# A change to a kernel

A Trainium2 kernel in Tile. Each change is traced through the code before it is run; then its result is given, and at the end why.

## The inputs

From the reference program:

~~~python
kernel_name = 'mk_conv_seq_d2_conv_nhwc64_547b87'
~~~

The reference program's inputs, by name, type and shape:

~~~text
x: float32 [8, 32, 32, 64]
L0_conv_W_curv: float32 [64, 64]
L0_conv_b_curv: float32 [64]
L0_conv_fn_gamma: float32 [64]
L0_conv_fn_beta: float32 [64]
L0_conv_W_det: float32 [64, 64]
L0_conv_b_det: float32 [64]
L0_conv_dw1: float32 [3, 3, 1, 64]
L0_conv_dw2: float32 [3, 3, 1, 64]
L0_conv_bn_gamma: float32 [64]
L0_conv_bn_beta: float32 [64]
L0_conv_W_coeff: float32 [128, 4]
L0_conv_b_coeff: float32 [4]
L0_conv_generators: float32 [4, 64, 64]
L0_conv_W_geo: float32 [384, 64]
L0_conv_b_geo: float32 [64]
L0_conv_W_hol: float32 [3, 64]
L0_conv_b_hol: float32 [64]
L0_conv_W_gate: float32 [64, 64]
L0_conv_b_gate: float32 [64]
L0_conv_layer_scale: float32 [64]
L1_conv_W_curv: float32 [64, 64]
L1_conv_b_curv: float32 [64]
L1_conv_fn_gamma: float32 [64]
L1_conv_fn_beta: float32 [64]
L1_conv_W_det: float32 [64, 64]
L1_conv_b_det: float32 [64]
L1_conv_dw1: float32 [3, 3, 1, 64]
L1_conv_dw2: float32 [3, 3, 1, 64]
L1_conv_bn_gamma: float32 [64]
L1_conv_bn_beta: float32 [64]
L1_conv_W_coeff: float32 [128, 4]
L1_conv_b_coeff: float32 [4]
L1_conv_generators: float32 [4, 64, 64]
L1_conv_W_geo: float32 [384, 64]
L1_conv_b_geo: float32 [64]
L1_conv_W_hol: float32 [3, 64]
L1_conv_b_hol: float32 [64]
L1_conv_W_gate: float32 [64, 64]
L1_conv_b_gate: float32 [64]
L1_conv_layer_scale: float32 [64]
~~~

## The kernel

This version passes the check below. Parts that the changes do not touch are left out, as marked.

~~~python
from contextlib import ExitStack, contextmanager
from itertools import islice
import concourse.bass as bass
import concourse.tile as tile
from concourse import mybir
from concourse._compat import with_exitstack
F32 = mybir.dt.float32
AF = mybir.ActivationFunctionType
ALU = mybir.AluOpType
B, HH, WW, D = 8, 32, 32, 64
S = HH * WW
NB = B // 2
CH = 512
G = 4
SHIFTS = (1, 2, 4)
EPS = 1e-6
P = 128
NW = 341
O1, O2, O3, O4 = 1, 5, 21, 85
VP = NW + 4
VW = NW + 16
S_D, S_3, S_I, S_2, A_4, A_D, A_3, A_1 = 128, 136, 160, 161, 177, 289, 297, 337
N_S, N_A = A_4, NW - S_2
A_REST = NW - 64
G_3R, G_2, G_3, G_I, G_1, G_H, G_F = 0, 24, 40, 80, 81, 85, 213
G_SHORT = (G_2, G_H + 8, G_H + 16)
M_GEO, M_GEOR, M_GN, M_GT, M_END = 6, 12, 15, 19, 23
NRAW = M_END * 64 + 8
B_CURV, B_DET, B_R, B_GATE, B_GEO, B_G, B_END = 0, 1, 2, 5, 6, 10, 14
(V_BCURV, V_GAMMA, V_BETA, V_BDET, V_BR, V_BNG, V_BNB, V_BGEO, V_BHOL, V_BGATE, V_LS, V_WH0) = (
    0, 1, 2, 3, 4, 7, 8, 9, 10, 11, 12, 13)
V_DW1, V_DW2, V_END = 14, 23, 32
C_ID, C_CEN, C_SEL, C_MV, C_MC, C_IDH, C_END = 0, 128, 256, 768, 770, 772, 804
K_MV, K_MC, K_IDH, K_END = 256, 258, 260, 292
SMALL = 9
HURRY = (6, 7)
PAIRS = (1, 3, 5)
ORDER = """
load:0 words:0 prep:0 stat:0 norm:0 coef:0 geo:0 cv1:0 cv2:0 v0:0 u0:0 u1:0 u2:0 u3:0 tr0:0 v1:0 tr1:0 gram:0 addg:0 fin:0 load:1 stat:1 norm:1 coef:1 geo:1 v0:1 u0:1 u1:1 u2:1 tr0:1 v1:1 tr1:1 gram:1 addg:1 load:2 stat:2 norm:2 coef:2 geo:2 cv1:2 cv2:2 u3:1 fin:1 v0:2 u0:2 u1:2 u2:2 u3:2 tr0:2 v1:2 tr1:2 gram:2 addg:2 fin:2 load:3 stat:3 norm:3 coef:3 geo:3 v0:3 u0:3 u1:3 u2:3 tr0:3 v1:3 tr1:3 gram:3 addg:3 stat:4 norm:4 coef:4 geo:4 cv1:4 cv2:4 u3:3 fin:3 v0:4 u0:4 u1:4 u2:4 u3:4 tr0:4 v1:4 tr1:4 fin:4 stat:5 norm:5 coef:5 geo:5 v0:5 u0:5 u1:5 u2:5 tr0:5 v1:5 tr1:5 stat:6 norm:6 coef:6 geo:6 cv1:6 cv2:6 u3:5 fin:5 v0:6 u0:6 u1:6 u2:6 u3:6 tr0:6 v1:6 tr1:6 fin:6 stat:7 norm:7 coef:7 geo:7 cv1:7 cv2:7 v0:7 u0:7 u1:7 u2:7 u3:7 tr0:7 v1:7 tr1:7 fin:7
"""
class Plan:
    SIGNAL = 0.08
    TABLES = (AF.Tanh, AF.Sqrt)
    class Group:
        pass
    class Engine:
        def __init__(self, plan, name, real):
            self.plan, self.name, self.real = plan, name, real
        def __getattr__(self, op):
            def issue(*args, **kwargs):
                self.plan.add(self.name, op, getattr(self.real, op), args, kwargs)
            return issue
    def __init__(self, tc):
        self.tc = tc
        self.groups = []
        self.open, self.depth = None, 0
        self.access = {}
        self.tags = {}
        self.stage, self.stages = None, {None: []}
    def engine(self, name, real):
        return Plan.Engine(self, name, real)
    def tile(self, pool, shape, tag, name, bufs):
        t = pool.tile(shape, F32, tag=tag, name=name, bufs=bufs)
        self.tags[t.tensor.name] = (tag, bufs)
        return t
    @contextmanager
    def together(self):
        self.depth += 1
        if self.depth == 1:
            self.open = [None]
        yield
        self.depth -= 1
        if self.depth == 0:
            self.open = None
    @staticmethod
    def extent(ap):
# ... lines 77 to 83 left out
        row, col = divmod(ap.offset % dims[0][0], pitch)
        rows = row + 1 + sum(st * (c - 1) // pitch for st, c in dims[1:] if st % pitch == 0)
        span = sum(st * (c - 1) for st, c in dims[1:] if st % pitch)
        if col + span < pitch:
            cols = col + span + 1
        else:
            rows += (col + span) // pitch
            col, cols = 0, pitch
        p = ap.start_partition()
        return ap.tensor.name, p, p + ap.shape[0], row, rows, col, cols, n
    def add(self, engine, op, call, args, kwargs):
        aps = [a for a in list(args) + list(kwargs.values()) if isinstance(a, bass.AP)]
        outs = [args[0]] + [kwargs[k] for k in ("accum_out",) if k in kwargs]
        if self.open is not None and self.open[0] is not None:
            g = self.open[0]
        else:
# ... lines 100 to 102 left out
            g.index = len(self.groups)
            self.groups.append(g)
            self.stages.setdefault(self.stage, []).append(g)
            if self.open is not None:
                self.open[0] = g
        assert g.engine == engine
        g.calls.append((op, call, args, kwargs))
        for a in aps:
            write = any(a is o for o in outs)
            name, *box, _ = self.extent(a)
            seen = self.access.setdefault(name, [])
            if name in self.tags and not seen:
                g.opens.append(name)
            bank = a.space == bass.MemoryType.PSUM
            for i, (h, other, w) in enumerate(seen):
                if h is g:
                    continue
                touch = (write or w) and all(
                    box[d] < other[d + 1] and other[d] < box[d + 1] for d in range(0, 6, 2)
                )
                if touch or (bank and h.engine != engine) or (i == 0 and name in self.tags):
                    (g.order if h.engine == engine and not h.dma and not g.dma else g.after).add(h)
            seen.append((g, box, write))
    def cost(self, g):
        total = transfer = 0.0
        free, begin = {}, -0.03
        for op, _, args, kwargs in g.calls:
            aps = [a for a in list(args) + list(kwargs.values()) if isinstance(a, bass.AP)]
            n = max(self.extent(a)[7] for a in aps)
            if g.dma:
                total += 1.2 if g.engine == "pool" else 0.65
                _, p0, p1, *_, n = self.extent(args[0])
                transfer += (p1 - p0) * n * 4 / (150e3 if "accum_op" in kwargs else 180e3)
            elif g.engine == "pe":
                _, p0, p1, *_, n = self.extent(args[0])
                _, k0, k1, *_ = self.extent(args[1])
                rows = range(k0 // 32, (k1 + 31) // 32) if k1 - k0 <= 64 else range(4)
                cols = range(p0 // 32, (p1 + 31) // 32) if p1 - p0 <= 64 else range(4)
                tiles = [(r, c) for r in rows for c in cols]
                begin = max([begin + (0.055 if k1 - k0 <= 32 else 0.03)] + [free.get(t, 0.0) for t in tiles])
                k = max(k1 - k0, p1 - p0)
# ... lines 144 to 147 left out
            elif g.engine == "dve":
                moving = [a for a in aps if self.extent(a)[7] > 1]
                if op == "reciprocal":
                    total += 0.1 + n * 6.5e-3
                elif len(moving) < 3 and all(a.space != bass.MemoryType.PSUM for a in moving):
                    total += 0.14 + n * 0.52e-3
                else:
                    total += 0.1 + n * 1.055e-3
            elif g.engine == "act":
                total += 0.2 + n * 0.833e-3
                g.table = args[2] if op == "activation" and args[2] in self.TABLES else None
            else:
                total += 0.1 + n * (0.5e-3 if op == "memset" else 2.3e-3)
        return total, transfer
    def schedule(self):
# ... lines 163 to 171 left out
        assert len(sequence) == len(self.groups), "the list leaves something out"
        waiting, free, users, of = {}, {}, {}, {}
        for i, g in enumerate(sequence):
            g.place, g.left = i, len(g.after) + len(g.order)
            for name in g.opens:
                tag, bufs = self.tags[name]
                waiting.setdefault(tag, []).append(name)
                free.setdefault(tag, [0.0] * bufs)
        for name in self.tags:
# ... lines 181 to 187 left out
        while ready:
            best = None
            for g in ready:
# ... lines 191 to 195 left out
                for name in g.opens:
                    tag = self.tags[name][0]
                    k = need.get(tag, 0)
                    if waiting[tag][k] != name or k >= len(free[tag]):
                        t = None
                        break
# ... lines 202 to 234 left out
    def issue(self):
        self.schedule()
        for g in sorted(self.groups, key=lambda g: (g.start, g.place)):
            for _, call, args, kwargs in g.calls:
                self.tc.keep_in_program_order(call(*args, **kwargs))
@with_exitstack
def conv_seq_kernel(ctx: ExitStack, tc: tile.TileContext, x, consts, packs, vecs, whols, bcoefs, out):
    nc = tc.nc
    plan = Plan(tc)
# ... lines 244 to 247 left out
    keep = ctx.enter_context(tc.tile_pool(name="keep", bufs=1))
    lay = ctx.enter_context(tc.tile_pool(name="lay", bufs=2))
    work = ctx.enter_context(tc.tile_pool(name="work", bufs=2))
    dram = ctx.enter_context(tc.tile_pool(name="dram", bufs=2, space=bass.MemoryType.DRAM))
    ps = ctx.enter_context(tc.tile_pool(name="ps", bufs=8, space=bass.MemoryType.PSUM))
    counter = [0]
    def name(s):
        counter[0] += 1
        return f"{s}_{counter[0]}"
    def bank(s="ps"):
        return plan.tile(ps, [P, CH], "ps", name(s), 8)
    def small(s):
        return plan.tile(work, [P, CH], "small", name(s), SMALL)
    def wide(s):
        return plan.tile(work, [P, G, CH], "wide", name(s), 4)
    cst = keep.tile([P, K_END], F32, tag="cst", name="cst")
    sp.dma_start(cst[:, 0:256], consts[:, 0:256])
    ident = cst[:, C_ID : C_ID + 128]
    eps_t = keep.tile([P, 1], F32, tag="eps", name="eps_t")
    dve.memset(eps_t, EPS)
    mv = keep.tile([P, 2, 2, 32], F32, tag="mv", name="mv")
    dve.memset(mv, 0.0)
    sel = keep.tile([P, 2, 128], F32, tag="sel", name="sel")
    idh = keep.tile([P, 64], F32, tag="idh", name="idh")
# ... lines 272 to 274 left out
    cen = keep.tile([P, 64], F32, tag="cen", name="cen")
# ... lines 276 to 278 left out
    idq = keep.tile([P, 32], F32, tag="idq", name="idq")
# ... lines 280 to 282 left out
    perm = keep.tile([P, 128], F32, tag="perm", name="perm")
    dve.memset(perm, 0.0)
    for to, of, n in (
        (0, G_H, 8), (S_3 - S_D, G_3 + 16, 24), (S_I - S_D, G_I, 1), (S_2 - S_D, G_2, 16),
        (A_D - A_REST + 64, G_H, 8), (A_3 - A_REST + 64, G_3, 40), (A_1 - A_REST + 64, G_1, 4),
    ):
        act.copy(perm[:, to : to + n], ident[:, of - G_2 : of - G_2 + n])
    X = keep.tile([P, NB * S], F32, tag="X", name="X")
    XNs = [keep.tile([P, HH + 2, WW + 2], F32, tag=f"XN{i}", name=f"XN{i}") for i in range(3)]
    Y4 = keep.tile([P, 4, 18, WW + 2], F32, tag="Y4", name="Y4")
    pool.memset(Y4, 0.0)
    Y1 = keep.tile([P, HH + 2, WW + 2], F32, tag="Y1", name="Y1")
# ... lines 295 to 299 left out
    def cols(q, c):
        return X[:, q * S + c * CH : q * S + (c + 1) * CH]
    def rows(t, c):
        return t[:, 1 + c * 16 : 17 + c * 16, 1 : WW + 1]
    def img(ap):
        return ap.rearrange("p (r w) -> p r w", w=WW)
    xr = x.rearrange("(h c p n) d -> c p h n d", h=2, c=2 * NB, p=P)
    outr = out.rearrange("(h c p n) d -> c p h (n d)", h=2, c=2 * NB, p=P)
    def load_chunk(q, c):
        xin = plan.tile(work, [P, 4, 2, 64], "small", name("xin"), SMALL)
        for h in range(2):
            (act if h and q == 0 else sp).dma_start(xin[:, :, h, :], xr[2 * q + c, :, h ^ c])
        pt = bank()
        for n in range(4):
            pe.transpose(pt[:, n * 128 : (n + 1) * 128], xin[:, n].rearrange("p h d -> p (h d)"), ident)
        act.copy(cols(q, c).rearrange("p (t n) -> p n t", n=4), pt.rearrange("p (n t) -> p n t", n=4))
    def store_chunk(q, c):
        pt = bank()
        xv = cols(q, c).rearrange("p (t n) -> p n t", n=4)
        for n in range(4):
            pe.transpose(pt[:, n * 128 : (n + 1) * 128], xv[:, n, :], ident)
        yo = plan.tile(work, [P, 2, 256], "small", name("yo"), SMALL)
        act.copy(yo.rearrange("p h (n d) -> p h n d", n=4), pt.rearrange("p (n h d) -> p h n d", n=4, h=2))
        for h in range(2):
            sp.dma_start(outr[2 * q + c][:, h], yo[:, h ^ c])
    class Layer:
        pass
    def letters_of(li):
        L = Layer()
        L.raw = wide(f"raw{li}").rearrange("p g n -> p (g n)")[:, 0:NRAW]
# ... lines 330 to 333 left out
        L.bd = lay.tile([P, B_END, 64], F32, tag="bd", name=f"bd{li}")
# ... lines 335 to 337 left out
        L.gw = lay.tile([P, G, 64], F32, tag="gw", name=f"gw{li}")
        dve.tensor_scalar_mul(L.gw, ga, -0.1)
        return L
    def prepare(L, li):
        side = sp if li else act
        raw, bd, gw = L.raw, L.bd, L.gw
        vec = lay.tile([P, V_END], F32, tag="vec", name=f"vec{li}")
# ... lines 345 to 349 left out
        bco = lay.tile([P, 1], F32, tag="bco", name=f"bco{li}")
# ... lines 351 to 356 left out
        geo = m[:, M_GEO : M_GEO + 6].rearrange("p (s t) d -> p t s d", t=2)
# ... lines 358 to 376 left out
        co = lay.tile([P, 2, 2, 32], F32, tag="co", name=f"co{li}")
# ... lines 378 to 384 left out
        br = lay.tile([P, 3], F32, tag="br", name=f"br{li}")
        tt(br, vec[:, V_BR : V_BR + 3], vec[:, V_BDET : V_BDET + 1].to_broadcast([P, 3]), ALU.add)
        dw2 = lay.tile([P, 9], F32, tag="dw2", name=f"dw2_{li}")
        dve.tensor_scalar_mul(dw2, vec[:, V_DW2 : V_DW2 + 9], vec[:, V_BNG : V_BNG + 1])
        dwx = lay.tile([P, 9], F32, tag="dwx", name=f"dwx{li}")
        for i in range(4):
            act.copy(dwx[i * 32 : i * 32 + 32], dw2[(i ^ 1) * 32 : (i ^ 1) * 32 + 32])
        taps = lay.tile([P, 3, 9, 32], F32, tag="taps", name=f"taps{li}")
        for i, w in enumerate((vec[:, V_DW1 : V_DW1 + 9], dw2, dwx)):
            tt(taps[:, i], w.unsqueeze(2).to_broadcast([P, 9, 32]), idq.unsqueeze(1).to_broadcast([P, 9, 32]), ALU.mult)
        lsh = lay.tile([P, 2], F32, tag="lsh", name=f"lsh{li}")
        dve.tensor_scalar_mul(lsh[:, 0:1], vec[:, V_LS : V_LS + 1], 0.5)
        dve.tensor_scalar_mul(lsh[:, 1:2], vec[:, V_BGATE : V_BGATE + 1], 0.5)
        hbc = lay.tile([P, 1], F32, tag="hbc", name=f"hbc{li}")
        tt(hbc, vec[:, V_BHOL : V_BHOL + 1], vec[:, V_BGEO : V_BGEO + 1], ALU.add)
        tt(hbc, hbc, vec[:, V_WH0 : V_WH0 + 1], ALU.add)
        wh2 = lay.tile([P, 3, 2, 64], F32, tag="wh2", name=f"wh2_{li}")
# ... lines 402 to 405 left out
        L.vec, L.wh, L.bco, L.co, L.hbc, L.br = vec, wh2, bco, co, hbc, br
        L.taps, L.lsh, L.dw2 = taps, lsh, dw2
        return L
    def v1(L, i):
        return L.vec[:, i : i + 1]
    def halves(specs):
        with plan.together():
            for h in range(2):
                for o, wt, mov, flip, start, stop in specs:
                    r = slice(h * 64, (h + 1) * 64)
                    t = (h ^ flip) * 64
                    pe.matmul(o[t : t + 64], wt[r], mov[r], start=start, stop=stop)
    def pairs_of_letters(L):
        gw, bd = L.gw, L.bd
        w2 = plan.tile(lay, [P, 24, 64], "w2", name("w2"), 1)
# ... lines 421 to 427 left out
        L.w2 = w2
        L.gram = plan.tile(lay, [P, NW + G_SHORT[2]], "gram", name("gram"), 1)
        L.parts = {}
    def gram(L, quarter):
        gw, bd, w2 = L.gw, L.bd, L.w2
        W = plan.tile(work, [P, 8, VP], "v", name("W"), 2)
        def js(jh):
            j0 = jh * 32 + quarter * 8
            return slice(j0, j0 + 8)
        def product(lefts, rights):
# ... lines 438 to 454 left out
            return [p[:, 0 : n * half] for p in pws]
        def place(at, words):
            act.copy(W[:, :, at : at + words.shape[1]], words.rearrange("p w j -> p j w"))
        letters = [bd[:, B_G + a] for a in range(G)]
# ... lines 459 to 486 left out
        L.parts[quarter] = pq = [bank("pq"), bank("pq")]
# ... lines 488 to 494 left out
    def add_gram(L, quarter):
        g0, g1, g2 = G_SHORT
        for pq, m, n, f in ((0, P, NW, 0), (1, g1 - g0, g2, NW)):
            to, part = L.gram[0:m, f : f + n], L.parts[quarter][pq][0:m, 0:n]
            if quarter == 0:
                dve.tensor_copy(to, part)
            else:
                dve.tensor_add(to, to, part)
    def traces_of_words(L):
        g0, g1, g2 = G_SHORT
        m = g1 - g0
        first, short = L.gram[:, 0:NW], L.gram[0:m, NW : NW + g2]
        T = lay.tile([P, N_S + N_A], F32, tag="T", name=name("T"))
        Tr = lay.tile([P, 16 + N_S], F32, tag="Tr", name=name("Tr"))
# ... lines 509 to 530 left out
        for d in range(1, 8):
            o = G_H + 16 * (8 - d)
            act.copy(back[:, d - 1, 0 : 16 - d], first[:, o + d : o + 16])
            act.copy(back[:, d - 1, 16 - d : 16], first[:, o : o + d])
        back = back.rearrange("p d x -> p (d x)")
        act.mul(T[:, 0:16], first[:, G_F : G_F + 16], 2.0)
        tt(T[:, 16:S_D], first[:, G_F + 16 : NW], back, ALU.add)
        tt(T[:, a0 + A_4 : a0 + A_D], back, first[:, G_F + 16 : NW], ALU.subtract)
        act.copy(T[0:16, N_S : a0 + A_4], t[0:16, N_S : a0 + A_4])
        act.copy(T[0:16, a0 + A_D :], t[0:16, a0 + A_D :])
        pt = bank()
        pe.transpose(pt[0:16, 0:128], T[:, N_S : a0 + A_4], ident)
        act.copy(T[0:16, a0 + A_4 : a0 + A_D], pt[0:16, 16:128])
        pe.transpose(pt[0:49, 128:256], T[:, S_D:N_S], ident)
        act.copy(Tr[0:49, 16 : 16 + S_D], pt[0:49, 128:256])
        pt = bank()
        pe.matmul(pt[64:128, 0:128], T[:, a0 + A_REST :], ident, start=True, stop=True)
        act.copy(Tr[64:128, 13:141], pt[64:128, 0:128])
        dve.memset(Tr[64:76], 0.0)
        pt = bank()
        with plan.together():
            for to, of, n in ((0, S_D, 49), (64, a0 + A_D, 52)):
                pe.matmul(pt[to : to + 64, 0:n], perm[0:m, to : to + 64], t[:, of : of + n], start=True, stop=True)
        for to, n, at in ((0, 49, 16 + S_D), (64, 52, 141)):
            act.copy(Tr[to : to + 64, at : at + n], pt[to : to + 64, 0:n])
        L.T, L.Tr = T, Tr
    class Unit:
        R = None
        @property
        def L(self):
            return Ls[self.n // NB]
    def statistics(U):
        L, q, XN = U.L, U.q, U.XN
        xs = [cols(q, c) for c in range(2)]
        U.xs = [xs[0], exchanged(xs[1], "xf")]
        st = bank("st")
        pc, px = [bank(), bank()], [bank(), bank()]
        halves([(pc[c], L.bd[:, B_CURV], xs[c], c, True, True) for c in range(2)])
        halves([(px[c], cen, xs[c], c, True, True) for c in range(2)])
        U.cv, sqs, t2s = [], [], []
        for c in range(2):
            U.cv.append(small("cv"))
            act.activation(U.cv[c], pc[c], AF.Tanh, bias=v1(L, V_BCURV))
            sqs.append(small("sq"))
            act.activation(sqs[c], px[c], AF.Square)
            act.copy(rows(XN, c), img(px[c]))
            t2s.append(small("t2"))
            act.activation(t2s[c], U.cv[c], AF.Square)
        for j, squares in enumerate((sqs, t2s)):
            with plan.together():
                for c in range(2):
                    for i in range(4):
# ... lines 583 to 586 left out
        U.st = st
    def normalise(U):
        L, XN, st = U.L, U.XN, U.st
        dev = small("dev")
        act.activation(dev[:, 0:256], st[:, 0:256], AF.Sqrt, bias=eps_t)
        rden = plan.tile(work, [P, 128], "rden", name("rden"), 1)
        dve.scalar_tensor_tensor(rden, dev[:, 128:256], 1.0, dev[:, 0:128], ALU.add, ALU.mult)
        dve.reciprocal(rden, rden)
        pr = [bank() for i in range(4)]
        with plan.together():
            for c in range(2):
                for i in range(4):
                    r = slice(32 * i, 32 * i + 32)
                    pe.matmul(pr[i][:, c * 128 : (c + 1) * 128], sel[r, c], rden[r], start=True, stop=True)
        for i in range(4):
            xn = XN[:, 1 : HH + 1].rearrange("p (c i r) w -> p i c r w", c=2, i=4)[:, i, :, :, 1 : WW + 1]
            dve.tensor_mul(xn, xn, pr[i][:, 0:256].rearrange("p (c r w) -> p c r w", c=2, w=WW))
        for c in range(2):
            xn = rows(XN, c)
            act.activation(xn, xn, AF.Identity, bias=v1(L, V_BETA), scale=v1(L, V_GAMMA))
    def coefficients(U, c, f):
        cb = plan.tile(work, [P, G, CH], "cb", name("cb"), 4)
        for h in range(2):
            sp.dma_start(cb[h * 64 : (h + 1) * 64], U.cd[h ^ f, :, c * CH : (c + 1) * CH].partition_broadcast(64))
        return cb
    def coefficients_of(U):
        L, q, XN = U.L, U.q, U.XN
        xn = [rows(XN, c) for c in range(2)]
        pd = [bank(), bank()]
        halves([(pd[c], L.bd[:, B_DET], xn[c], c, True, True) for c in range(2)])
        det, sq = [], []
        for c in range(2):
            det.append(small("det"))
            act.activation(det[c], pd[c], AF.Identity, bias=v1(L, V_BDET))
            sq.append(wide("sq"))
            act.activation(sq[c][:, 3], pd[c], AF.Square, bias=v1(L, V_BDET))
        p8 = bank()
        with plan.together():
            for j, rows8 in enumerate((det, U.cv)):
                for i in range(4):
# ... lines 627 to 629 left out
                    )
        c8 = small("c8")
        act.activation(c8[:, 0:256], p8[:, 0:256], AF.Tanh, bias=L.bco)
        cd = plan.tile(dram, [2, G, S + 8], "cd", name("cd"), 4)
        cf = cd.rearrange("h g s -> (h g) s")
        for i in range(4):
            sp.dma_start(cf[:, i * 256 : (i + 1) * 256], c8[32 * i : 32 * i + 8, 0:256])
        sp.dma_start(cf[:, S : S + 8], c8[0:8, 0:8])
        ct = plan.tile(work, [P, 8, 11], "ct", name("ct"), 1)
        sp.dma_start(ct, bass.AP(tensor=cf.tensor, offset=cf.offset, ap=[[8, P], [S + 8, 8], [1, 11]]))
        U.cd = cd
        U.cb = [coefficients(U, 0, 0), coefficients(U, 1, 0)]
        ce = plan.tile(work, [P, 11, 2, 6], "cj", name("cj"), 2)
        turned = ct.rearrange("p (h g) j -> p j h g", h=2)
        act.copy(ce[:, :, :, 0:4], turned)
        act.copy(ce[:, :, :, 4:6], turned[:, :, :, 0:2])
        U.ce = ce
        U.sq = sq
    def features(U):
        L, XN, sq = U.L, U.XN, U.sq
        xn = [rows(XN, c) for c in range(2)]
        for i in range(3):
            pr = [bank(), bank()]
            halves([(pr[c], L.bd[:, B_R + i], xn[c], c, True, True) for c in range(2)])
            for c in range(2):
                act.activation(sq[c][:, i], pr[c], AF.Square, bias=L.br[:, i : i + 1])
        pg = [bank(), bank()]
        for i in range(4):
            halves([(pg[c], L.bd[:, B_GEO + i], sq[c][:, i], c, i == 0, i == 3) for c in range(2)])
        U.geo = []
        for c in range(2):
            geo = plan.tile(work, [P, CH], "GEO", name("GEO"), 4)
            act.copy(geo, pg[c])
            U.geo.append(geo)
    def tap(t, i):
        return t[:, i // 3 : i // 3 + HH, i % 3 : i % 3 + WW]
    def inner(t):
        return t[:, 1 : HH + 1, 1 : WW + 1]
    TURN = (0, 2, 1, 3)
    def convolve_on_vector(U):
        act.mul(inner(Y1), tap(U.XN, 0), v1(U.L, V_DW1))
        for i in range(1, 9):
            dve.scalar_tensor_tensor(inner(Y1), tap(U.XN, i), v1(U.L, V_DW1 + i), inner(Y1), ALU.mult, ALU.add)
    def convolve_again_on_vector(U):
        xn = inner(U.XN)
        act.activation(xn, xn, AF.Identity, bias=v1(U.L, V_BNB), scale=-1.0)
        for i in range(9):
            dve.scalar_tensor_tensor(xn, tap(Y1, i), U.L.dw2[:, i : i + 1], xn, ALU.mult, ALU.add)
    def shifted(i, k):
        return 16 * k + i // 3, 16 * k + i // 3 + 16, i % 3, i % 3 + WW
    def convolve_once(U):
        if U.n in PAIRS:
            return
        if U.n - 1 not in PAIRS:
            convolve_on_vector(U)
            return
        pair = (units[U.n - 1], U)
        py = [bank("py") for k in range(4)]
        for part in range(3):
            with plan.together():
                for i in range(3 * part, 3 * part + 3):
                    for r in range(4):
                        p = slice(32 * r, 32 * r + 32)
                        for k in range(4):
                            o = (r + TURN[k]) % 4 * 32
                            y0, y1, x0, x1 = shifted(i, k % 2)
                            V = pair[k // 2]
                            pe.matmul(
                                py[k][o : o + 32], V.L.taps[p, 0, i], V.XN[p, y0:y1, x0:x1],
                                start=(i == 0), stop=(i == 8),
                            )
        for k in range(4):
            act.copy(Y4[:, k, 1:17, 1 : WW + 1], img(py[k]))
            row, of = (17, slice(0, WW)) if k % 2 == 0 else (0, slice(CH - WW, CH))
            for h in range(2):
                act.copy(Y4[h * 64 : (h + 1) * 64, k, row, 1 : WW + 1], py[k ^ 1][(1 - h) * 64 : (2 - h) * 64, of])
    def convolve_again(U):
        if U.n in PAIRS:
            return
        if U.n - 1 not in PAIRS:
            convolve_again_on_vector(U)
            return
        pair = (units[U.n - 1], U)
        py = [bank("py") for k in range(4)]
        for part in range(3):
            with plan.together():
                for i in range(3 * part, 3 * part + 3):
                    for r in range(4):
# ... lines 718 to 725 left out
        for k in range(4):
            V = pair[k // 2]
            xn = rows(V.XN, k % 2)
            dve.scalar_tensor_tensor(xn, img(py[k]), v1(V.L, V_BNB), xn, ALU.add, ALU.subtract)
    def exchanged(src, s):
        t = small(s)
        d = t if len(src.shape) == 2 else img(t)
        for h in range(2):
            act.copy(d[h * 64 : (h + 1) * 64], src[(1 - h) * 64 : (2 - h) * 64])
        return t
    def spread(cb, xk):
        u = wide("u")
        if len(xk.shape) == 2:
            dve.tensor_mul(u, cb, xk.unsqueeze(1).to_broadcast([P, G, CH]))
        else:
            dve.tensor_mul(
                u.rearrange("p g (r w) -> p g r w", w=WW),
                cb.rearrange("p g (r w) -> p g r w", w=WW),
                xk.unsqueeze(1).to_broadcast([P, G, CH // WW, WW]),
            )
        return u
    def apply(L, us, more=()):
        pa = [bank(), bank()]
        with plan.together():
            for g in range(G):
                halves([(pa[c], L.bd[:, B_G + g], us[c][:, g], c, g == 0, g == G - 1 and not more) for c in range(2)])
            for i, pair in enumerate(more):
                halves([(pa[c], idh, pair[c], c, False, i == len(more) - 1) for c in range(2)])
        return pa
    def word_coefficients(U, b):
        tt = dve.tensor_tensor
        c0, c1 = U.ce[:, 0:10, b], U.ce[:, 1:11, b]
        def of_pairs(s, left, right, op):
            t = plan.tile(work, [P, 10, 24], s, name(s), 1)
            tt(
                t.rearrange("p j (a b) -> p j a b", b=4),
                left.unsqueeze(3).to_broadcast([P, 10, 6, 4]),
                right,
                op,
            )
            return t
        def along(t):
            return t[:, :, 0:4].unsqueeze(2).to_broadcast([P, 10, 6, 4])
        ut = of_pairs("ut", c1, along(c0), ALU.mult)
        un = of_pairs("un", c0, along(c1), ALU.mult)
        u1 = of_pairs("u1", c0, c1.unsqueeze(3).to_broadcast([P, 10, 6, 4]), ALU.add)
        near, far = slice(0, 8), slice(2, 10)
        def ahead(t, d0, d1, step, n):
            s = t[:, :, d0 * step : d0 * step + n]
            ap = [list(x) for x in s.ap]
            return bass.AP(tensor=s.tensor, offset=s.offset, ap=[ap[0], ap[1], [step, d1 - d0], [1, n]])
        def here(t, nd):
            return t[:, :, 0:16].unsqueeze(2).to_broadcast([P, 8, nd, 16])
        def block(t, at, nd):
            return t[:, 0:8, at : at + 16 * nd].rearrange("p j (d x) -> p j d x", x=16)
        v = plan.tile(work, [P, 8, VP], "v", name("v"), 2)
        pv = plan.tile(work, [P, 4, VW], "pv", name("pv"), 2)
        scr = pv.rearrange("p j w -> p (j w)")[:, 0:1024].rearrange("p (j x) -> p j x", j=8)
        tt(block(v, 0, 9), here(ut[:, near], 9), ahead(un[:, far], 0, 9, 1, 16), ALU.mult)
        pool.memset(v[:, :, S_I:S_2], 1.0)
        tt(block(scr, 0, 8), ahead(ut[:, near], 1, 9, 1, 16), here(un[:, far], 8), ALU.mult)
        tt(v[:, :, A_4:A_3], v[:, :, 16:S_3], scr[:, :, 0:120], ALU.subtract)
        tt(v[:, :, 16:S_3], v[:, :, 16:S_3], scr[:, :, 0:120], ALU.add)
        fwd, rev = block(v, A_3, 3), block(scr, 0, 2)
        tmp, tmr = block(scr, 32, 3), block(scr, 32, 2)
        tt(fwd, here(u1[:, near], 3), ahead(ut[:, far], 0, 3, 4, 16), ALU.mult)
        tt(tmp, here(un[:, near], 3), ahead(u1[:, far], 0, 3, 4, 16), ALU.mult)
        tt(fwd, fwd, tmp, ALU.add)
        tt(rev, ahead(u1[:, near], 1, 3, 4, 16), here(ut[:, far], 2), ALU.mult)
        tt(tmr, ahead(un[:, near], 1, 3, 4, 16), here(u1[:, far], 2), ALU.mult)
        tt(rev, rev, tmr, ALU.add)
        pairs = v[:, :, A_3 + 16 : A_1]
        tt(v[:, :, S_3:S_I], pairs, scr[:, :, 0:24], ALU.subtract)
        tt(pairs, pairs, scr[:, :, 0:24], ALU.add)
        tt(v[:, :, A_1:NW], u1[:, near, 0:16:4], u1[:, far, 0:16:4], ALU.add)
        v2 = v[:, :, S_2:A_4]
        tt(
            scr[:, :, 0:16].rearrange("p j (a b) -> p j a b", a=4),
            u1[:, near, 0:16].rearrange("p j (a b) -> p j a b", a=4),
            u1[:, far, 0:16:4].unsqueeze(2).to_broadcast([P, 8, 4, 4]),
            ALU.mult,
        )
        tt(v2, un[:, near, 0:16], un[:, far, 0:16], ALU.add)
        tt(v2, v2, scr[:, :, 0:16], ALU.add)
        tt(pv[:, :, 0:16], un[:, 0:4, 0:16], un[:, 4:8, 0:16], ALU.add)
        for a, z, a_from in ((0, 112, 1), (112, P - 1, 113), (P - 1, P, 0)):
            sp.dma_start(pv[a:z, :, 16:VW], v[a_from : a_from + z - a, 0:4, 0:NW])
        pool.dma_start(pv[:, :, 16:VW], v[:, 0:4, 0:NW], accum_op=ALU.add)
        return v, pv
    def correlate(U, v, pv):
        pc = [bank("pc"), bank("pc")]
        for to, m0, f, n in ((pc[0][:, 0:N_S], 0, 16, N_S), (pc[0][:, N_S : N_S + N_A], S_2, 16 + S_2, N_A)):
            with plan.together():
                for j in range(4):
                    pe.matmul(to, v[:, 4 + j, m0 : m0 + 128], pv[:, j, f : f + n], start=(j == 0), stop=(j == 3))
        n = 16 + N_S
        with plan.together():
            for j in range(4):
                for t, m0, f in ((0, S_D, 0), (64, A_REST, VW - n)):
                    pe.matmul(
                        pc[1][t : t + 64, 0:n], v[:, 4 + j, m0 : m0 + 64], pv[:, j, f : f + n], start=(j == 0), stop=(j == 3)
                    )
        return pc
    def contract(U, b, pc):
        if U.R is None:
            U.R = plan.tile(work, [P, 3, 2], "R", name("R"), 2)
            U.R2 = plan.tile(work, [P, 2], "R2", name("R2"), 2)
        T, Tr, R, R2 = U.L.T, U.L.Tr, U.R, U.R2
        dump = small("dump")
        bs, i, n = slice(b, b + 1), S_I - S_D, 16 + N_S
        stt = dve.scalar_tensor_tensor
        stt(dump[:, 0 : N_S + N_A], pc[0][:, 0 : N_S + N_A], 1.0, T, ALU.mult, ALU.mult, accum_out=R[:, 0, bs])
        stt(dump[:, 0:n], pc[1][:, 0:n], 1.0, Tr, ALU.mult, ALU.mult, accum_out=R[:, 1, bs])
        stt(
            dump[i : i + 1, 0:16], pc[1][i : i + 1, 0:16], 1.0, Tr[i : i + 1, 16 + S_2 : n], ALU.mult, ALU.mult,
            accum_out=R2[i : i + 1, bs],
        )
        act.activation(R[:, 2, bs], pc[0][:, S_I:S_2], AF.Copy, scale=T[:, S_I:S_2])
        act.activation(
            R[0:64, 2, bs], pc[1][0:64, 16 + S_I : 16 + S_2], AF.Identity, bias=R[0:64, 2, bs], scale=Tr[0:64, 16 + S_I : 16 + S_2]
        )
    def hol_bias(U):
        L, R, R2, i = U.L, U.R, U.R2, S_I - S_D
        dve.tensor_add(R[i : i + 1, 2], R[i : i + 1, 2], R[i : i + 1, 1])
        ph = bank()
        o = ph[:, 0:2]
        with plan.together():
            pe.matmul(o, L.wh[:, 2], R[:, 0], start=True, stop=False)
            pe.matmul(o, L.wh[:, 2], R[:, 1], start=False, stop=False)
            pe.matmul(o, L.wh[:, 1], R[:, 2], start=False, stop=False)
            pe.matmul(o, L.wh[i : i + 1, 0], R2[i : i + 1], start=False, stop=True)
        hb = plan.tile(work, [P, 2], "hb", name("hb"), 2)
        act.activation(hb[0:64], ph[0:64, 0:2], AF.Identity, bias=L.hbc[0:64])
        for i in range(2):
            act.activation(hb[64:128, i : i + 1], ph[64:128, 1 - i : 2 - i], AF.Identity, bias=L.hbc[64:128])
        return hb
    def add_later(to, of):
        pool.dma_start(to, of, accum_op=ALU.add)
    def start_skip(U):
        U.pa = apply(U.L, [spread(U.cb[c], U.xs[c]) for c in range(2)])
    def second_skip(U):
        turned = plan.tile(work, [P, G, CH], "cb", name("cb"), 4)
        for h in range(2):
            act.copy(turned[h * 64 : (h + 1) * 64], U.cb[1][(1 - h) * 64 : (2 - h) * 64])
        cbs = [U.cb[0], turned]
        us = []
        for c in range(2):
            us.append(spread(cbs[c], U.pa[c]))
            y1 = small("y1")
            act.mul(y1, U.pa[c], -0.3)
            pool.dma_start(cols(U.q, c), y1, accum_op=ALU.add)
        U.pa = apply(U.L, us)
    def third_skip(U):
        us = []
        for c in range(2):
            u = wide("u")
            dve.scalar_tensor_tensor(
                u, U.pa[c].unsqueeze(1).to_broadcast([P, G, CH]), -0.001, U.cb[c], ALU.mult, ALU.mult
            )
            us.append(u)
            y2 = small("y2")
            act.mul(y2, U.pa[c], 0.03)
            x = cols(U.q, c)
            if c == 0:
                pool.dma_start(x, y2, accum_op=ALU.add)
            else:
                for h in range(2):
                    pool.dma_start(x[h * 64 : (h + 1) * 64], y2[(1 - h) * 64 : (2 - h) * 64], accum_op=ALU.add)
        pa = apply(U.L, us)
        for c in range(2):
            x = cols(U.q, c)
            if U.n in HURRY:
                dve.tensor_add(x, x, pa[c])
            else:
                y3 = small("y3")
                act.copy(y3, pa[c])
                add_later(x, y3)
    def traces(U, b, vp):
        contract(U, b, correlate(U, *vp))
    def stream(U):
        cx = [rows(U.XN, c) for c in range(2)]
        us = [spread(U.cb[c], cx[c]) for c in range(2)]
        for c in range(2):
            dve.tensor_add(img(U.geo[c]), img(U.geo[c]), cx[c])
        pa = apply(U.L, us, more=(U.geo,) if U.n in HURRY else ())
        U.stream = [small("stream"), small("stream")]
        for c in range(2):
            act.copy(U.stream[c], pa[c])
            if U.n not in HURRY:
                add_later(U.stream[c], U.geo[c])
    def finish(U):
        L = U.L
        hb = hol_bias(U)
        for c in range(2):
            act.activation(U.stream[c], U.stream[c], AF.Identity, bias=hb[:, c : c + 1])
        pg = [bank(), bank()]
        end = U.n == 2 * NB - 1
        halves([(pg[c], L.bd[:, B_GATE], U.stream[c], 0 if end else c, True, True) for c in range(2)])
        for c in range(2):
            gate = small("gate")
            act.activation(gate, pg[c], AF.Tanh, bias=L.lsh[:, 1:2], scale=0.5)
            if c and not end:
                gate = exchanged(gate, "gx")
            x = cols(U.q, c)
            if U.n in HURRY:
                dve.scalar_tensor_tensor(gate, gate, 1.0, U.stream[c], ALU.add, ALU.mult)
                dve.scalar_tensor_tensor(x, gate, L.lsh[:, 0:1], x, ALU.mult, ALU.add)
            else:
                act.mul(U.stream[c], U.stream[c], L.lsh[:, 0:1])
                dve.scalar_tensor_tensor(gate, gate, 1.0, U.stream[c], ALU.add, ALU.mult)
                add_later(x, gate)
        if U.last:
            for c in range(2):
                store_chunk(U.q, c)
    units = []
    for n in range(2 * NB):
        U = Unit()
        U.n, U.q, U.last, U.XN = n, n % NB, n >= NB, XNs[n % 3]
        units.append(U)
    Ls = [None, None]
    def load(U):
        if not U.last:
            if U.n == 0:
                Ls[0] = letters_of(0)
            load_chunk(U.q, 0)
            load_chunk(U.q, 1)
            if U.n == 0:
                sp.dma_start(cst[:, 256:K_END], consts[:, C_MV:C_END])
                sp.dma_start(sel.rearrange("p c n -> p (c n)"), consts[:, C_SEL : C_SEL + 256])
                for i in range(2):
                    for c in range(2):
                        dve.tensor_copy(mv[:, i, c, c : c + 8 : 4], cst[:, K_MV + 2 * i : K_MV + 2 * i + 2])
                prepare(Ls[0], 0)
    def prepare_next(U):
        if U.n == 0:
            Ls[1] = letters_of(1)
            prepare(Ls[1], 1)
    def gram_of_next(U):
        if U.n < 4:
            if U.n == 0:
                pairs_of_letters(Ls[1])
            gram(Ls[1], U.n)
    def add_gram_of_next(U):
        if U.n < 4:
            add_gram(Ls[1], U.n)
        if U.n == 3:
            traces_of_words(Ls[1])
    def first_words(U):
        if U.n == 0:
            pairs_of_letters(Ls[0])
            for quarter in range(4):
                gram(Ls[0], quarter)
                add_gram(Ls[0], quarter)
            traces_of_words(Ls[0])
    def first_v(U):
        U.v0 = word_coefficients(U, 0)
    def second_v(U):
        U.v1 = word_coefficients(U, 1)
    def first_traces(U):
        traces(U, 0, U.v0)
    def second_traces(U):
        traces(U, 1, U.v1)
    stages = dict(
        load=load,
        words=first_words,
        prep=prepare_next,
        stat=statistics,
        norm=normalise,
        coef=coefficients_of,
        geo=features,
        cv1=convolve_once,
        cv2=convolve_again,
        v0=first_v,
        u0=start_skip,
        u1=second_skip,
        u2=third_skip,
        u3=stream,
        tr0=first_traces,
        v1=second_v,
        tr1=second_traces,
        gram=gram_of_next,
        addg=add_gram_of_next,
        fin=finish,
    )
    late = ("u3", "fin")
    def record(U, names):
        for stage in names:
            plan.stage = f"{stage}:{U.n}"
            stages[stage](U)
    for U in units:
        for stage in stages:
            if U.n not in PAIRS or stage not in late:
                record(U, [stage])
            if stage == "cv2" and U.n - 1 in PAIRS:
                record(units[U.n - 1], late)
    plan.issue()
# ... lines 1022 to 1036 left out
def _layer(np, inputs, li):
    w = {k[len(f"L{li}_conv_") :]: np.asarray(v) for k, v in inputs.items() if k.startswith(f"L{li}_conv_")}
    geo = w["W_geo"].reshape(6, 64, 64)
    mats = [w["W_curv"], w["W_det"]] + [np.roll(w["W_det"], s, axis=1) for s in SHIFTS] + [w["W_gate"]]
    mats += list(geo) + [np.roll(geo[2 * i + 1], s, axis=0) for i, s in enumerate(SHIFTS)]
    mats += list(w["generators"]) + [g.T for g in w["generators"]]
    mats += [w["W_coeff"][:64], w["W_coeff"][64:]]
# ... lines 1044 to 1054 left out
def kernel(**inputs):
# ... lines 1056 to 1059 left out
    from concourse.bass_utils import run_bass_kernel_spmd as _run
    nc = _bacc.Bacc("TRN2", target_bir_lowering=False, num_devices=1)
    arrays = {}
    def given(name, a):
        a = _np.ascontiguousarray(a)
        arrays[name] = a
        return nc.dram_tensor(name, a.shape, _mybir.dt.from_np(a.dtype), kind="ExternalInput").ap()
# ... lines 1067 to 1070 left out
    out = nc.dram_tensor("out_0", (B * S, D), _mybir.dt.float32, kind="ExternalOutput").ap()
    with _tile.TileContext(nc) as tc:
        conv_seq_kernel(tc, x, consts, *args, out)
    r = _run(nc, [arrays], core_ids=[0])
    return _np.asarray(r.results[0]["out_0"]).reshape(B, HH, WW, D)
~~~

## The check

Each version is built for the chip and then run in the instruction-level simulator with its race detector on. The run must end, and the outputs must be finite and agree with the reference within bounds. A version can fail by a data race, a semaphore race, a deadlock, NaN or inf, wrong values, a read of memory that it has not written, or a refusal by the build. The simulator fills memory that was never written with NaN and refuses most reads of bytes that still belong to an earlier tile. Tile gives a tile its slot at its first write; tiles of one tag take their slots in the order in which the code first writes them, while other ready work may be reordered; a deadlock over slots is found when the kernel is built. The race detector takes semaphore waits and drains, with what follows from them, as order. Queue order serves between TensorE's matmuls and transposes, except in the row-tile case below; on another engine it does not order a compute instruction's write after an earlier compute instruction's read, whatever the distance. It also counts as data races, when nothing orders them, two engines on one PSUM bank and 32-partition quadrant, reads included; two matmuls from different row tiles of one tiling mode into one bank and quadrant; and two Pool instructions in which different Q7 cores both read or both write the same 16 partitions, the cores being counted from each operand's start partition. A wait on an engine's compute instruction covers its earlier compute instructions. Most reads of SBUF or PSUM bytes last written under another tensor's name are refused, padding included.

## Change 1, to the kernel above

~~~diff
--- before.py
+++ after.py
@@ -33,10 +33,10 @@
 C_ID, C_CEN, C_SEL, C_MV, C_MC, C_IDH, C_END = 0, 128, 256, 768, 770, 772, 804
 K_MV, K_MC, K_IDH, K_END = 256, 258, 260, 292
 SMALL = 9
-HURRY = (6, 7)
+COPIED = (1, 3, 5)
 PAIRS = (1, 3, 5)
 ORDER = """
-load:0 words:0 prep:0 stat:0 norm:0 coef:0 geo:0 cv1:0 cv2:0 v0:0 u0:0 u1:0 u2:0 u3:0 tr0:0 v1:0 tr1:0 gram:0 addg:0 fin:0 load:1 stat:1 norm:1 coef:1 geo:1 v0:1 u0:1 u1:1 u2:1 tr0:1 v1:1 tr1:1 gram:1 addg:1 load:2 stat:2 norm:2 coef:2 geo:2 cv1:2 cv2:2 u3:1 fin:1 v0:2 u0:2 u1:2 u2:2 u3:2 tr0:2 v1:2 tr1:2 gram:2 addg:2 fin:2 load:3 stat:3 norm:3 coef:3 geo:3 v0:3 u0:3 u1:3 u2:3 tr0:3 v1:3 tr1:3 gram:3 addg:3 stat:4 norm:4 coef:4 geo:4 cv1:4 cv2:4 u3:3 fin:3 v0:4 u0:4 u1:4 u2:4 u3:4 tr0:4 v1:4 tr1:4 fin:4 stat:5 norm:5 coef:5 geo:5 v0:5 u0:5 u1:5 u2:5 tr0:5 v1:5 tr1:5 stat:6 norm:6 coef:6 geo:6 cv1:6 cv2:6 u3:5 fin:5 v0:6 u0:6 u1:6 u2:6 u3:6 tr0:6 v1:6 tr1:6 fin:6 stat:7 norm:7 coef:7 geo:7 cv1:7 cv2:7 v0:7 u0:7 u1:7 u2:7 u3:7 tr0:7 v1:7 tr1:7 fin:7
+load:0 words:0 prep:0 stat:0 norm:0 coef:0 geo:0 cv1:0 cv2:0 v0:0 u0:0 u1:0 u2:0 gp:0 u3:0 tr0:0 v1:0 tr1:0 gram:0 addg:0 fin:0 load:1 stat:1 norm:1 coef:1 geo:1 v0:1 u0:1 u1:1 u2:1 tr0:1 v1:1 tr1:1 gram:1 addg:1 load:2 stat:2 norm:2 coef:2 geo:2 cv1:2 cv2:2 u3:1 fin:1 v0:2 u0:2 u1:2 u2:2 gp:2 u3:2 tr0:2 v1:2 tr1:2 gram:2 addg:2 fin:2 load:3 stat:3 norm:3 coef:3 geo:3 v0:3 u0:3 u1:3 u2:3 tr0:3 v1:3 tr1:3 gram:3 addg:3 stat:4 norm:4 coef:4 geo:4 cv1:4 cv2:4 u3:3 fin:3 v0:4 u0:4 u1:4 u2:4 gp:4 u3:4 tr0:4 v1:4 tr1:4 fin:4 stat:5 norm:5 coef:5 geo:5 v0:5 u0:5 u1:5 u2:5 tr0:5 v1:5 tr1:5 stat:6 norm:6 coef:6 geo:6 cv1:6 cv2:6 u3:5 fin:5 v0:6 u0:6 u1:6 u2:6 gp:6 u3:6 tr0:6 v1:6 tr1:6 fin:6 stat:7 norm:7 coef:7 geo:7 cv1:7 cv2:7 v0:7 u0:7 u1:7 u2:7 gp:7 u3:7 tr0:7 v1:7 tr1:7 fin:7
 """
 class Plan:
     SIGNAL = 0.08
@@ -650,17 +650,29 @@
         xn = [rows(XN, c) for c in range(2)]
         for i in range(3):
             pr = [bank(), bank()]
-            halves([(pr[c], L.bd[:, B_R + i], xn[c], c, True, True) for c in range(2)])
+            halves([(pr[c], L.bd[:, B_R + i], xn[c], c ^ (i < 2 and U.n not in COPIED), True, True) for c in range(2)])
             for c in range(2):
                 act.activation(sq[c][:, i], pr[c], AF.Square, bias=L.br[:, i : i + 1])
-        pg = [bank(), bank()]
-        for i in range(4):
-            halves([(pg[c], L.bd[:, B_GEO + i], sq[c][:, i], c, i == 0, i == 3) for c in range(2)])
-        U.geo = []
-        for c in range(2):
-            geo = plan.tile(work, [P, CH], "GEO", name("GEO"), 4)
-            act.copy(geo, pg[c])
-            U.geo.append(geo)
+        if U.n in COPIED:
+            pg = [bank(), bank()]
+            for i in range(4):
+                halves([(pg[c], L.bd[:, B_GEO + i], sq[c][:, i], c, i == 0, i == 3) for c in range(2)])
+            U.geo = []
+            for c in range(2):
+                geo = plan.tile(work, [P, CH], "GEO", name("GEO"), 2)
+                act.copy(geo, pg[c])
+                U.geo.append(geo)
+    def feature_sums(U):
+        if U.n in COPIED:
+            return
+        U.sums = [bank(), bank()]
+        w = U.L.bd[:, B_GEO : B_GEO + 4]
+        with plan.together():
+            for i in range(2):
+                for k in (i, i + 2):
+                    j = 2 * i + 2 - k
+                    halves([(U.sums[0], w[:, k], U.sq[0][:, k], int(k < 2), i == 0 and k == i, False),
+                            (U.sums[1], w[:, j], U.sq[1][:, j], int(j < 2), i == 0 and k == i, False)])
     def tap(t, i):
         return t[:, i // 3 : i // 3 + HH, i % 3 : i % 3 + WW]
     def inner(t):
@@ -744,11 +756,12 @@
                 xk.unsqueeze(1).to_broadcast([P, G, CH // WW, WW]),
             )
         return u
-    def apply(L, us, more=()):
-        pa = [bank(), bank()]
+    def apply(L, us, more=(), pa=None):
+        first = pa is None
+        pa = pa or [bank(), bank()]
         with plan.together():
             for g in range(G):
-                halves([(pa[c], L.bd[:, B_G + g], us[c][:, g], c, g == 0, g == G - 1 and not more) for c in range(2)])
+                halves([(pa[c], L.bd[:, B_G + g], us[c][:, g], c, first and g == 0, g == G - 1 and not more) for c in range(2)])
             for i, pair in enumerate(more):
                 halves([(pa[c], idh, pair[c], c, False, i == len(more) - 1) for c in range(2)])
         return pa
@@ -859,8 +872,6 @@
         for i in range(2):
             act.activation(hb[64:128, i : i + 1], ph[64:128, 1 - i : 2 - i], AF.Identity, bias=L.hbc[64:128])
         return hb
-    def add_later(to, of):
-        pool.dma_start(to, of, accum_op=ALU.add)
     def start_skip(U):
         U.pa = apply(U.L, [spread(U.cb[c], U.xs[c]) for c in range(2)])
     def second_skip(U):
@@ -894,25 +905,25 @@
         pa = apply(U.L, us)
         for c in range(2):
             x = cols(U.q, c)
-            if U.n in HURRY:
-                dve.tensor_add(x, x, pa[c])
-            else:
-                y3 = small("y3")
-                act.copy(y3, pa[c])
-                add_later(x, y3)
+            dve.tensor_add(x, x, pa[c])
     def traces(U, b, vp):
         contract(U, b, correlate(U, *vp))
     def stream(U):
         cx = [rows(U.XN, c) for c in range(2)]
         us = [spread(U.cb[c], cx[c]) for c in range(2)]
-        for c in range(2):
-            dve.tensor_add(img(U.geo[c]), img(U.geo[c]), cx[c])
-        pa = apply(U.L, us, more=(U.geo,) if U.n in HURRY else ())
+        if U.n in COPIED:
+            for c in range(2):
+                dve.tensor_add(img(U.geo[c]), img(U.geo[c]), cx[c])
+            pa = apply(U.L, us, more=(U.geo,))
+            U.stream = [small("stream"), small("stream")]
+            for c in range(2):
+                act.copy(U.stream[c], pa[c])
+            return
+        turned = exchanged(cx[1], "cx")
+        apply(U.L, us, pa=U.sums)
         U.stream = [small("stream"), small("stream")]
-        for c in range(2):
-            act.copy(U.stream[c], pa[c])
-            if U.n not in HURRY:
-                add_later(U.stream[c], U.geo[c])
+        dve.tensor_add(img(U.stream[0]), img(U.sums[0]), cx[0])
+        dve.tensor_add(U.stream[1], U.sums[1], turned)
     def finish(U):
         L = U.L
         hb = hol_bias(U)
@@ -926,14 +937,9 @@
             act.activation(gate, pg[c], AF.Tanh, bias=L.lsh[:, 1:2], scale=0.5)
             if c and not end:
                 gate = exchanged(gate, "gx")
+            dve.scalar_tensor_tensor(gate, gate, 1.0, U.stream[c], ALU.add, ALU.mult)
             x = cols(U.q, c)
-            if U.n in HURRY:
-                dve.scalar_tensor_tensor(gate, gate, 1.0, U.stream[c], ALU.add, ALU.mult)
-                dve.scalar_tensor_tensor(x, gate, L.lsh[:, 0:1], x, ALU.mult, ALU.add)
-            else:
-                act.mul(U.stream[c], U.stream[c], L.lsh[:, 0:1])
-                dve.scalar_tensor_tensor(gate, gate, 1.0, U.stream[c], ALU.add, ALU.mult)
-                add_later(x, gate)
+            dve.scalar_tensor_tensor(x, gate, L.lsh[:, 0:1], x, ALU.mult, ALU.add)
         if U.last:
             for c in range(2):
                 store_chunk(U.q, c)
@@ -993,6 +999,7 @@
         norm=normalise,
         coef=coefficients_of,
         geo=features,
+        gp=feature_sums,
         cv1=convolve_once,
         cv2=convolve_again,
         v0=first_v,
~~~

### Trace

1. The hunks, in order.
 - Constants: `HURRY = (6, 7)` becomes `COPIED = (1, 3, 5)`. `ORDER` gains `gp:0`, `gp:2`, `gp:4`, `gp:6` and `gp:7`, each just before `u3`.
 - `features`: the flips of the three `pr` products change for uncopied units. The `pg` products and the `GEO` tiles (bufs 4 to 2) remain only for copied units.
 - `feature_sums` is new: two banks, `U.sums`, sixteen matmuls, and later reads of `U.sq` (tag "sq", 4 slots).
 - `apply` takes `pa` and keeps accumulating into it.
 - `add_later` goes. `third_skip` always adds on the Vector engine.
 - `stream` has a copied path and a path that continues in `U.sums`. A new `exchanged(cx[1], "cx")` takes a "small" slot.
 - `finish` uses the two Vector operations for every unit.
 - The stage table gains `gp`.

2. Stage list and build. B = 8 and NB = 4, so units run 0 to 7. `feature_sums` returns at once for units 1, 3 and 5, which have no `gp` in `ORDER`; the other five do. In `stages`, `gp` is recorded after `geo` and before `cv1`, so its reads of `U.sq` come after the writes in `coefficients_of` and `features`. The body of `schedule` is partly left out. Its printed assert wants every group listed, and `gp` groups exist only for 0, 2, 4, 6 and 7, all listed.

3. Data layout: does the flip algebra stay right? `halves` reads rows `h*64` and writes rows `(h ^ flip)*64`.
 - For c = 0, `c ^ (i < 2 ...)` gives flips 1, 1, 0, and `sq[0][:, 3]` comes from `det`, flip 0. So features 0 and 1 are swapped in `sq[0]`, 2 and 3 are not. `sums[0]` uses `int(k < 2)`, which swaps 0 and 1 back: all four arrive unswapped.
 - For c = 1 the flips are 0, 0, 1, and `det` gives 1. `sums[1]` uses `int(j < 2)`: features 0 and 1 are swapped now, 2 and 3 already were. All four arrive swapped.
 - `apply` uses flip c: unswapped for 0, swapped for 1. `turned` is `cx[1]` swapped. The layouts agree, as `finish` expects, so wrong values do not come from here.

4. Which features are summed? i = 0: k = 0 with j = 2, then k = 2 with j = 0. i = 1: k = 1 with j = 3, then k = 3 with j = 1. Each bank sees all four features once. `start` is true only at i = 0, k = 0, in both halves and both banks, so each bank's four quadrants are cleared once. `apply` passes `first and g == 0`, which is false with `pa` given, so the sum is kept. The accumulation flags hold.

5. Which row tile writes which quadrants? Operands have 64 rows and outputs 64 partitions, so every one of these matmuls is in the 64 by 64 tiling mode. Call the row tiles R0 (rows 0 to 63) and R1 (rows 64 to 127). The first trips of `feature_sums`, in issue order:
 - k = 0, j = 2, h = 0: R0 into `sums[0][64:128]`; R0 into `sums[1][0:64]`.
 - h = 1: R1 into `sums[0][0:64]`; R1 into `sums[1][64:128]`.
 - k = 2, j = 0, h = 0: R0 into `sums[0][0:64]`; R0 into `sums[1][64:128]`.
 - h = 1: R1 into `sums[0][64:128]`; R1 into `sums[1][0:64]`.
 So `sums[0][0:64]` is written by R1 at the third matmul and by R0 at the fifth. The bank and quadrants are the same and the row tiles differ. i = 1 repeats the pattern: the ninth to twelfth matmuls return to the first row tiles, the last four change again. Each of the four bank halves meets both row tiles.

6. Does anything order the third matmul before the fifth? All sixteen stand in one `plan.together()` block and become one group on TensorE. In `add` an access of the same group is skipped (`if h is g: continue`), and even two TensorE groups would get only `order`. The waits the fifth can have are for its operands, `U.sq[0][:, 2]` from ScalarE and the weights. Those producers waited only for matmuls issued before the third, so waiting for them says nothing about the third matmul's completion. `keep_in_program_order` gives issue order. The Trainium skill's PSUM page says that different row tiles may not access one PSUM bank at the same time and that software must synchronise them; two such writes into one bank and quadrant raise a collision, or silently give wrong sums at small widths. These outputs are 512 columns. The TensorE page describes matmuls in different row groups as running concurrently, starts about 4 ns apart. Queue order therefore does not serve here.

7. Is that a pattern that other sums have too? The removed path does not show it: `pg[c]` used flip c for every feature, so each half of a bank had one row tile. In the old stream `apply` and `idh` both used flip c. `convolve_once` gives `o = (r + TURN[k]) % 4 * 32`, a single row tile per quadrant of each bank. `hol_bias` mixes 128-row matmuls with a one-row one, which are different modes. The mixing within one mode is new with `feature_sums`.

8. `apply(U.L, us, pa=U.sums)` adds a further case. The last `gp` matmuls, at k = 3, j = 1, are R0 into `sums[0][0:64]` and into `sums[1][64:128]`. `apply` for c = 0 uses R0 into `[0:64]`, the same tile; for c = 1, R0 into `sums[1][64:128]`, the same tile. So the final writers agree and this junction adds little. The earlier changes stand.

9. Slots. `sq` now lives until `gp`, after `u2`, holding two slots of a "sq"/wide kind across `u0` to `u2`. The `wide` helper gives 4 slots, so the other two serve each pair of `u` tiles, which retire at their `apply`. The next `coef` stands after `gp` in `ORDER`. No cycle appears. `GEO` with two slots serves units 1, 3, 5: `u3:1` precedes `geo:3`, and `u3:3` precedes `geo:5`. `U.sums` opens at `gp` and `u3` follows without opening banks.

10. Vector operands. `tensor_add(U.stream[1], U.sums[1], turned)` has one PSUM input and one SBUF input, both [128, 512], legal by the PSUM page's limit of one PSUM tensor input. `dve.tensor_add(x, x, pa[c])` is likewise legal. Removing `add_later` removes accumulating DMAs, and the remaining accesses to `X` are tracked by overlap. `turned` is written in both halves by `exchanged` before its read.

11. Weighing. Values, flags, slots and operand rules hold. The fault is in step 5: for unit 0 already, R1 and R0 write one bank and the same quadrants with only queue order between them. It is met on every schedule, since the sixteen matmuls are one consecutive group. The forecast is a data race on the PSUM bank of `U.sums[0]`, at the k = 2 matmul against the k = 0 matmul.

Verdict before the run: it fails with a data race (chance of passing: 8 in 100).

### Result

The version failed with a data race.

~~~text
PsumBankConflict: PSUM bank conflict (core 0): PE WRITE(ps_113_219) and the earlier PE WRITE(ps_113_219) both use PSUM bank 0, partitions 0-31, and nothing orders them: the earlier instruction is PE instruction #420 and engine PE is only synchronized with PE instructions through #401. PSUM collision: two Tensor Engine matmuls from different row tiles (stationary operands at SBUF partitions 64 and 0, tiling mode 64x64) write the same PSUM bank quadrant (partitions 0-63 and 0-63) without ordering. The PE array runs different row tiles of one tiling mode concurrently; on trn2 this is NRT error 1004 (PSUM_COLLISION) at 4 or more fp32 columns per matmul and silently wrong sums at 1-2 columns.
Prior Instruction I-1827 :  PE Matmult out=[dt.float32@ps_113_219_set:[[512, 64], [1, 512]]] in=[dt.float32@sq_97_203_set+131072:[[2048, 64], [1, 512]], dt.float32@bd0_84_set+57728:[[896, 64], [1, 64]]] start_tensor_calc=True stop_tensor_calc=False tile_size=(64, 64) tile_position=(64, 0) 
Current Instruction I-1829 :  PE Matmult out=[dt.float32@ps_113_219_set:[[512, 64], [1, 512]]] in=[dt.float32@sq_97_203_set+1024:[[2048, 64], [1, 512]], dt.float32@bd0_84_set+512:[[896, 64], [1, 64]]] start_tensor_calc=False stop_tensor_calc=False tile_size=(64, 64) tile_position=(0, 0) 
~~~

## Trying a fix

Steps 5 and 6 found it. I-1827, at position (64, 0), reads sq_97_203 at 131072: row 64, feature 0, the third matmul. I-1829, at (0, 0), reads offset 1024: row 0, feature 2, the fifth. Both write ps_113_219, partitions 0-63, while only PE instructions through #401 are covered, not #420.

~~~diff
--- before.py
+++ after.py
@@ -620,5 +620,9 @@
             act.activation(det[c], pd[c], AF.Identity, bias=v1(L, V_BDET))
             sq.append(wide("sq"))
-            act.activation(sq[c][:, 3], pd[c], AF.Square, bias=v1(L, V_BDET))
+            direct = c == 0 or U.n in COPIED
+            act.activation(sq[c][:, 3 if direct else 0], pd[c], AF.Square, bias=v1(L, V_BDET))
+            if not direct:
+                for h in range(2):
+                    act.copy(sq[c][h * 64 : (h + 1) * 64, 3], sq[c][(1 - h) * 64 : (2 - h) * 64, 0])
         p8 = bank()
         with plan.together():
@@ -651,5 +655,5 @@
         for i in range(3):
             pr = [bank(), bank()]
-            halves([(pr[c], L.bd[:, B_R + i], xn[c], c ^ (i < 2 and U.n not in COPIED), True, True) for c in range(2)])
+            halves([(pr[c], L.bd[:, B_R + i], xn[c], c if U.n in COPIED else 0, True, True) for c in range(2)])
             for c in range(2):
                 act.activation(sq[c][:, i], pr[c], AF.Square, bias=L.br[:, i : i + 1])
@@ -669,9 +673,6 @@
         w = U.L.bd[:, B_GEO : B_GEO + 4]
         with plan.together():
-            for i in range(2):
-                for k in (i, i + 2):
-                    j = 2 * i + 2 - k
-                    halves([(U.sums[0], w[:, k], U.sq[0][:, k], int(k < 2), i == 0 and k == i, False),
-                            (U.sums[1], w[:, j], U.sq[1][:, j], int(j < 2), i == 0 and k == i, False)])
+            for k in range(G):
+                halves([(U.sums[c], w[:, k], U.sq[c][:, k], c, k == 0, False) for c in range(2)])
     def tap(t, i):
         return t[:, i // 3 : i // 3 + HH, i % 3 : i % 3 + WW]
~~~

Each half of each sums bank now meets one row tile, in the feature sums and in apply. All squares arrive unswapped, so flip c gives the layouts that stream expects. Feature 3 of chunk 1 is squared into column 0, exchanged into column 3, and column 0 is rewritten afterwards; Tile orders these accesses. No new slot or bank is needed. The remaining risks are a changed schedule and a fault past the point where the run stopped. Chance of passing: 87 in 100.

The patched version passed the check.

The run confirms that with flip `c` throughout, the feature sums and `apply` run without a conflict and agree with the reference; the patched version was not run on a chip. The patch cures the fault and keeps the accumulation in `U.sums`. It gives up the mixed flips: in uncopied units both `pr` products use flip 0, so the same two array tiles, and ScalarE gains two copies. No run tested one hunk alone.

## Why change 1 failed

The rule that decides stands in the Trainium skill's PSUM page: different row tiles of one tiling mode need synchronisation when they write one bank and quadrant. TensorE queue order does not supply it. Before the change, the fixed flip `c` gave each half of a `pg` bank a single row tile, so queue order was enough.

A chip is harmed too: the PSUM page measured error 1004 at four or more fp32 columns, and these have 512 (this kernel not run there).

The trace in hindsight. Steps 5 and 6 decided it, and both hold. Two statements in step 1 are false. "the flips of the three `pr` products change" should be two, because `i < 2` leaves i = 2 at flip c. `U.sq` (tag "sq", 4 slots) should be tag "wide", since `wide` passes that tag to `plan.tile`. Neither touches the finding, and step 3 uses the right flips. Its line on `third_skip` holds for `pa` alone, since `y2` is still added by `pool.dma_start`. Step 8 names only the h = 0 half of the last trip: the last two matmuls are R1, into `sums[0][64:128]` and `sums[1][0:64]`, where `apply` uses R1 too, so its conclusion holds. The first run already showed that no deadlock over slots stopped the build. The patched version passed with the same `gp` stage, slot counts and Vector operands, which bears out the outcome of steps 9 and 10 for that version, though `schedule` is left out in part. No second fault appeared.

To carry over. When several matmuls of one tiling mode write one PSUM bank, as when an accumulation mixes swapped and unswapped halves, list the row tile behind each write to each bank quadrant. Where the tile changes, look for a wait that covers the earlier matmul, since TensorE queue order does not serve between row tiles.
